# Ordering at the hand-over from weight folding and part staging to the attention pipeline in a hand-synchronised decoder layer

A Trainium2 kernel in raw Bass, reviewed for correctness before it was run.

## The reference

~~~python
import numpy as np
import jax
import jax.numpy as jnp
def _softmax(x, axis=-1):
    return jax.nn.softmax(x, axis=axis)
def _gelu(x):
    return jax.nn.gelu(x, approximate=True)
def _silu(x):
    return jax.nn.silu(x)
def _sigmoid(x):
    return jax.nn.sigmoid(x)
def _layernorm(x, axis=-1, eps=1e-05):
    m = jnp.mean(x, axis=axis, keepdims=True)
    v = jnp.var(x, axis=axis, keepdims=True)
    return (x - m) / jnp.sqrt(v + eps)
def _scatter_add(tgt, idx, src, axis=0):
    return tgt.at[idx].add(src)
def _segment_sum(src, seg, n):
    return jax.ops.segment_sum(src, seg, n)
kernel_name = 'mk_decoder_postln_d1_seqx_r4_4f0264'
def setup_inputs(seed: int=0):
    np.random.seed(seed)
    _w = jnp.asarray
    def _rec_inputs():
        import jax
        import jax.numpy as jnp
        _rk = jax.random.key(seed)
        x = 7.22e-05 + 1 * jax.random.normal(jax.random.fold_in(_rk, 1), (1, 2048, 256), jnp.float32)
        _lenS = 2048 - jax.random.randint(jax.random.fold_in(_rk, 7), (1,), 0, max(1, 2048 // 4) + 1, jnp.int32)
        _lenS2 = 1601 - jax.random.randint(jax.random.fold_in(_rk, 8), (1,), 0, max(1, 1601 // 4) + 1, jnp.int32)
        _ctx_1024P = jax.random.normal(jax.random.fold_in(_rk, 11), (1, 16, 256), jnp.float32)
        _ctx_1024c = jax.random.dirichlet(jax.random.fold_in(_rk, 511), 0.3 * jnp.ones((16,), jnp.float32), (1, 1601))
        _ctx_1024t = jnp.einsum('bsk,bkd->bsd', _ctx_1024c, _ctx_1024P)
        _ctx_1024t = _ctx_1024t * jax.lax.rsqrt(jnp.mean(jnp.square(_ctx_1024t)) + 1e-12) * 0.953939
        ctx_1024 = 4.13588e-05 + 0.999923 * (_ctx_1024t + 0.3 * jax.random.normal(jax.random.fold_in(_rk, 611), (1, 1601, 256), jnp.float32))
        return (x, ctx_1024)
    x, ctx_1024 = _rec_inputs()
    def _L0_attn_setup():
        import jax, jax.numpy as jnp
        import numpy as np
        EMBED_DIM = 256
        NUM_HEADS = 16
        HEAD_DIM = EMBED_DIM // NUM_HEADS
        key = jax.random.key(seed)
        k1, k2, k3 = jax.random.split(key, 3)
        inputs = jax.random.normal(k1, (4, 512, EMBED_DIM), dtype=jnp.float32)
        rotation_params = jax.random.normal(k2, (NUM_HEADS, HEAD_DIM), dtype=jnp.float32)
        entangle_params = jax.random.normal(k3, (NUM_HEADS, HEAD_DIM), dtype=jnp.float32)
        return {'inputs': inputs, 'rotation_params': rotation_params, 'entangle_params': entangle_params}
    _L0_attn_all = _L0_attn_setup()
    _L0_attn_in = {k: v for k, v in _L0_attn_all.items() if k in ('rotation_params', 'entangle_params')}
    del _L0_attn_all
    def _L0_xattn_setup():
        import math
        import jax, jax.numpy as jnp
        import numpy as np
        H = 16
        D_MODEL = 256
        DK = D_MODEL // H
        K_FACTOR = 2
        def _time_delay_agg_inference(v, corr):
            B, _, _, L = v.shape
            top_k = min(int(K_FACTOR * math.log(L)), L)
            mean_value = jnp.mean(corr, axis=(1, 2))
            weights, delay = jax.lax.top_k(mean_value, top_k)
            tmp_corr = jax.nn.softmax(weights, axis=-1)
            idx = (delay[:, :, None] + jnp.arange(L)) % L
            gathered = jnp.take_along_axis(v[:, None], idx[:, :, None, None, :], axis=-1)
            return jnp.einsum('bk,bkhdl->bhdl', tmp_corr, gathered)
        key = jax.random.key(seed)
        ks = jax.random.split(key, 11)
        B, L, D = (4, 512, D_MODEL)
        s = 1.0 / math.sqrt(D)
        return {'queries': jax.random.normal(ks[0], (B, L, D), jnp.float32), 'keys': jax.random.normal(ks[1], (B, L, D), jnp.float32), 'values': jax.random.normal(ks[2], (B, L, D), jnp.float32), 'Wq': jax.random.normal(ks[3], (D, H * DK), jnp.float32) * s, 'bq': jnp.zeros((H * DK,), jnp.float32), 'Wk': jax.random.normal(ks[4], (D, H * DK), jnp.float32) * s, 'bk': jnp.zeros((H * DK,), jnp.float32), 'Wv': jax.random.normal(ks[5], (D, H * DK), jnp.float32) * s, 'bv': jnp.zeros((H * DK,), jnp.float32), 'Wo': jax.random.normal(ks[6], (H * DK, D), jnp.float32) * s, 'bo': jnp.zeros((D,), jnp.float32)}
    _L0_xattn_all = _L0_xattn_setup()
    _L0_xattn_in = {k: v for k, v in _L0_xattn_all.items() if k in ('Wq', 'bq', 'Wk', 'bk', 'Wv', 'bv', 'Wo', 'bo')}
    del _L0_xattn_all
    def _L0_ffn_setup():
        import jax, jax.numpy as jnp
        import numpy as np
        B, S, IN, OUT = (4, 2048, 256, 256)
        EPS = 1e-06
        def _xla_quantized_matmul(x2d, weight_q, weight_scale):
            amax = jnp.max(jnp.abs(x2d), axis=-1, keepdims=True)
            x_scale = jnp.maximum(amax, EPS) / 127.0
            x_q = jnp.clip(jnp.round(x2d / x_scale), -128, 127).astype(jnp.int8)
            acc = jax.lax.dot_general(x_q, weight_q, (((1,), (1,)), ((), ())), preferred_element_type=jnp.int32)
            return acc.astype(jnp.float32) * x_scale * weight_scale[None, :]
        key = jax.random.key(seed)
        k1, k2, k3, k4 = jax.random.split(key, 4)
        x = jax.random.normal(k1, (B, S, IN), dtype=jnp.float32)
        weight_q = jax.random.randint(k2, (OUT, IN), -128, 128, dtype=jnp.int32).astype(jnp.int8)
        weight_scale = jax.random.uniform(k3, (OUT,), dtype=jnp.float32, minval=0.001, maxval=0.01)
        bias = jax.random.normal(k4, (OUT,), dtype=jnp.float32) * 0.01
        return {'x': x, 'weight_q': weight_q, 'weight_scale': weight_scale, 'bias': bias}
    _L0_ffn_all = _L0_ffn_setup()
    _L0_ffn_in = {k: v for k, v in _L0_ffn_all.items() if k in ('weight_q', 'weight_scale', 'bias')}
    del _L0_ffn_all
    return {'x': x, 'ctx_1024': ctx_1024, 'L0_attn_rotation_params': _L0_attn_in['rotation_params'], 'L0_attn_entangle_params': _L0_attn_in['entangle_params'], 'L0_xattn_Wq': _L0_xattn_in['Wq'], 'L0_xattn_bq': _L0_xattn_in['bq'], 'L0_xattn_Wk': _L0_xattn_in['Wk'], 'L0_xattn_bk': _L0_xattn_in['bk'], 'L0_xattn_Wv': _L0_xattn_in['Wv'], 'L0_xattn_bv': _L0_xattn_in['bv'], 'L0_xattn_Wo': _L0_xattn_in['Wo'], 'L0_xattn_bo': _L0_xattn_in['bo'], 'L0_ffn_weight_q': _L0_ffn_in['weight_q'], 'L0_ffn_weight_scale': _L0_ffn_in['weight_scale'], 'L0_ffn_bias': _L0_ffn_in['bias']}
def reference(x, ctx_1024, L0_attn_rotation_params, L0_attn_entangle_params, L0_xattn_Wq, L0_xattn_bq, L0_xattn_Wk, L0_xattn_bk, L0_xattn_Wv, L0_xattn_bv, L0_xattn_Wo, L0_xattn_bo, L0_ffn_weight_q, L0_ffn_weight_scale, L0_ffn_bias):
    import jax
    import jax.numpy as jnp
    def _L0_attn_ref(inputs, rotation_params, entangle_params):
        import jax, jax.numpy as jnp
        import numpy as np
        EMBED_DIM = 256
        NUM_HEADS = 16
        HEAD_DIM = EMBED_DIM // NUM_HEADS
        B, T, _ = inputs.shape
        x = inputs.reshape(B, T, NUM_HEADS, HEAD_DIM).transpose(0, 2, 1, 3)
        q = x * rotation_params[None, :, None, :]
        k = x * entangle_params[None, :, None, :]
        v = x
        scale = 1.0 / np.sqrt(HEAD_DIM).astype(np.float32)
        attn_scores = jnp.einsum('bhid,bhjd->bhij', q, k) * scale
        attn_weights = jax.nn.softmax(attn_scores, axis=-1)
        out = jnp.einsum('bhij,bhjd->bhid', attn_weights, v)
        out = out.transpose(0, 2, 1, 3).reshape(B, T, EMBED_DIM)
        return out
    def _L0_xattn_ref(queries, keys, values, Wq, bq, Wk, bk, Wv, bv, Wo, bo):
        import math
        import jax, jax.numpy as jnp
        import numpy as np
        H = 16
        D_MODEL = 256
        DK = D_MODEL // H
        K_FACTOR = 2
        def _time_delay_agg_inference(v, corr):
            B, _, _, L = v.shape
            top_k = min(int(K_FACTOR * math.log(L)), L)
            mean_value = jnp.mean(corr, axis=(1, 2))
            weights, delay = jax.lax.top_k(mean_value, top_k)
            tmp_corr = jax.nn.softmax(weights, axis=-1)
            idx = (delay[:, :, None] + jnp.arange(L)) % L
            gathered = jnp.take_along_axis(v[:, None], idx[:, :, None, None, :], axis=-1)
            return jnp.einsum('bk,bkhdl->bhdl', tmp_corr, gathered)
        B, Lq, _ = queries.shape
        Lk = keys.shape[1]
        q = (queries @ Wq + bq).reshape(B, Lq, H, DK)
        k = (keys @ Wk + bk).reshape(B, Lk, H, DK)
        v = (values @ Wv + bv).reshape(B, Lk, H, DK)
        if Lq > Lk:
            pad = ((0, 0), (0, Lq - Lk), (0, 0), (0, 0))
            k = jnp.pad(k, pad)
            v = jnp.pad(v, pad)
        else:
            k = k[:, :Lq]
            v = v[:, :Lq]
        qt = jnp.transpose(q, (0, 2, 3, 1))
        kt = jnp.transpose(k, (0, 2, 3, 1))
        vt = jnp.transpose(v, (0, 2, 3, 1))
        qf = jnp.fft.rfft(qt)
        kf = jnp.fft.rfft(kt)
        c = qf.real * kf.real + 1j * -(qf.imag * kf.imag)
        corr = jnp.fft.irfft(c, n=Lq).astype(qt.dtype)
        agg = _time_delay_agg_inference(vt, corr)
        out = jnp.transpose(agg, (0, 3, 1, 2)).reshape(B, Lq, H * DK)
        return out @ Wo + bo
    def _L0_ffn_ref(x, weight_q, weight_scale, bias):
        import jax, jax.numpy as jnp
        import numpy as np
        B, S, IN, OUT = (4, 2048, 256, 256)
        EPS = 1e-06
        def _xla_quantized_matmul(x2d, weight_q, weight_scale):
            amax = jnp.max(jnp.abs(x2d), axis=-1, keepdims=True)
            x_scale = jnp.maximum(amax, EPS) / 127.0
            x_q = jnp.clip(jnp.round(x2d / x_scale), -128, 127).astype(jnp.int8)
            acc = jax.lax.dot_general(x_q, weight_q, (((1,), (1,)), ((), ())), preferred_element_type=jnp.int32)
            return acc.astype(jnp.float32) * x_scale * weight_scale[None, :]
        orig_shape = x.shape
        x2d = x.reshape(-1, orig_shape[-1])
        out = _xla_quantized_matmul(x2d, weight_q, weight_scale)
        out = out.reshape(*orig_shape[:-1], out.shape[-1])
        out = out + bias
        return out
    x = _layernorm(x + _L0_attn_ref(x, L0_attn_rotation_params, L0_attn_entangle_params), axis=-1)
    x = _layernorm(x + _L0_xattn_ref(x, ctx_1024, ctx_1024, L0_xattn_Wq, L0_xattn_bq, L0_xattn_Wk, L0_xattn_bk, L0_xattn_Wv, L0_xattn_bv, L0_xattn_Wo, L0_xattn_bo), axis=-1)
    x = _layernorm(x + _L0_ffn_ref(x, L0_ffn_weight_q, L0_ffn_weight_scale, L0_ffn_bias), axis=-1)
    return x
_drawn_inputs = setup_inputs
def setup_inputs(seed=0):
    import zlib
    import numpy as np
    out = dict(_drawn_inputs(seed))
    spreads = {'L0_xattn_bq': (0.0, 2.0),
     'L0_xattn_bk': (0.0, 0.1),
     'L0_xattn_bv': (0.0, 0.1),
     'L0_xattn_bo': (0.0, 0.1)}
    factors = {'L0_ffn_bias': 44.124}
    for name, (base, spread) in spreads.items():
        noise = np.random.default_rng([zlib.crc32(name.encode()), seed]).standard_normal(out[name].shape)
        drawn = base * np.exp(spread * noise) if base else spread * noise
        out[name] = jnp.asarray(drawn.astype(out[name].dtype))
    for name, factor in factors.items():
        out[name] = (out[name] * factor).astype(out[name].dtype)
    return out
~~~

## The kernel before

This version failed with a data race:

~~~text
PsumBankConflict: PSUM bank conflict (core 0): PE WRITE(ps) and the earlier Activation READ(ps) both use PSUM bank 3, partitions 0-31, and nothing orders them: the earlier instruction is Activation instruction #15 and engine PE is only synchronized with Activation instructions through #13. Two engines may not access one 2048-byte PSUM bank within the same 32-partition quadrant at the same time, reads included and whether or not their bytes overlap (here partitions 0-0 on Activation and 0-127 on PE): the bank is one single-ported RAM per partition and the hardware does not arbitrate. On trn2 the NEFF runs to completion and NRT reports TRAINIUM_NC_ERROR_TYPE_PSUM_COLLISION (NRT_EXEC_COMPLETED_WITH_ERR, code 1004), a colliding read can return corrupted data and a colliding Activation or DVE write is mostly dropped; measured for every pairing of a PE write, an Activation read or write and a DVE read or write in one block, clean across quadrants and across banks. Order the two with a semaphore wait, or put them on different banks. (neuron-cc's scheduler fences such pairs, in a pass concourse does not run; Tile serializes the accesses to each PSUM bank.)
Prior Instruction I-4720 : ACT Activation out=[dt.float32@t85_133_set:[[1, 1], [1, 1]]] in=[dt.float32@ps_set+1540:[[4096, 1], [1, 1]], 0, 1, 0] func=ActivationFunctionType.Copy  update:S[fold_sb]++1
[cut]
~~~

Parts that the change does not touch are left out, as marked.

~~~python
from contextlib import ExitStack
import math
import numpy as np
import concourse.bass as bass
from concourse import mybir
P = 128
F32 = mybir.dt.float32
BF16 = mybir.dt.bfloat16
I32 = mybir.dt.int32
ALU = mybir.AluOpType
ACT = mybir.ActivationFunctionType
AX = mybir.AxisListType
L, D, H, DH = 2048, 256, 16, 16
NT = L // P
LC = 1601
NCT = (LC + P - 1) // P
CT = D // P
ROWS = 6 * DH
KROWS = ROWS + 3
RING = 4
LOOPS = 3
UNITS = 16
AHEAD = 19
CHUNK = 512
NF = 9
EPS = 1e-5
TOPK = int(2 * math.log(L))
NEG = -3.0e38
ROUND = 1.5 * 2.0 ** 23
C1, S1, R2 = math.cos(math.pi / 8), math.sin(math.pi / 8), math.sqrt(0.5)
K_PARTS = [(0, 3, 0), (48, 2, 0), (80, 1, 0)]
Q_PARTS = [(0, 1, 0), (16, 1, 0), (32, 1, 0), (48, 1, 1), (64, 1, 1), (80, 1, 2)]
LOADS = len(K_PARTS) + len(Q_PARTS)
# ... lines 34 to 56 left out
def decoder_layer(nc, A, out):
    ctx = ExitStack()
    base = (nc.sbuf_base + 31) // 32 * 32
    KB = 1024
# ... lines 61 to 64 left out
    O_X, O_Y, O_KV, O_KQ = 0, 16 * KB, 32 * KB, 64 * KB
    O_SP, O_P, O_OSB, O_V = 88 * KB, 120 * KB, 136 * KB, 140 * KB
# ... lines 67 to 127 left out
    gtmp = sb(O_OSB, [P, 2, 2, P])
    c_big = sb(O_OSB, [P, 8, D])
    z = sb(O_SP, [P, NF, 2, D])
    zs = sb(O_SP + 18 * KB, [P, 30, D])
    x2 = sb(O_Y, [P, NT, D])
    x2b = sb(O_KV, [P, NT, D])
    xq = sb(O_KV + 16 * KB, [P, 4, D])
    xqc = sb(O_KV + 20 * KB, [P, 4, D])
    xqb = sb(O_KV + 24 * KB, [P, NT, D], BF16)
    xqT = sb(O_KV + 32 * KB, [P, NT, D], BF16)
    y3 = sb(O_SP, [P, NT, D])
    x3 = sb(O_X, [P, NT, D])
    ps = ctx.enter_context(nc.psum_tensor("ps", [P, 8, CHUNK], F32))
    mx_ps = [ps[:, 0:2, :], ps[:, 2:4, :]]
    ex_ps = [ps[:, 4, :], ps[:, 5, :]]
    o_ps = [ps[:, 6 + n, :] for n in range(2)]
    out_t = [ps[:, 6 + n, 0:NT * 17].rearrange("p (s c d) -> p s c d", s=4, d=17) for n in range(2)]
    mt_ps = [ps[:, 6 + n, 384:448].bitcast(BF16) for n in range(2)]
    ks = nc.dram_tensor("k_parts", [3, D, L], BF16, kind="Internal").ap()
    qs = nc.dram_tensor("q_parts", [3, D, L], BF16, kind="Internal").ap()
    sems = {}
    def S(name):
        if name not in sems:
            sems[name] = ctx.enter_context(nc.semaphore(name))
        return sems[name]
    HALF = L // 2
    PIECES = [(0, 0, slice(0, HALF)), (1, 0, slice(0, HALF)), (0, 0, slice(HALF, L)), (1, 0, slice(HALF, L)),
              (0, 1, slice(0, L)), (1, 1, slice(0, L))]
    CTX_BANKS = (4, 5, 7)
    kq_loaded = [S(f"kq_loaded{b}") for b in range(RING)]
    m_rows = [S(f"m_rows{b}") for b in range(RING)]
    parts_out = [S(f"parts_out{c}") for c in range(CT)]
    SLOT_R = {0: 0, 8: 1, 4: 2, 2: 4, 6: 5, 1: 8, 7: 9, 3: 10, 5: 11}
    SLOT_I = {4: 3, 2: 6, 6: 7, 1: 12, 7: 13, 3: 14, 5: 15}
    F_ORDER = [0, 8, 4, 2, 6, 1, 7, 3, 5]
    block = ctx.enter_context(nc.Block())
    def load(sp, b, h):
        for r, n, m in K_PARTS:
            sp.dma_start(k_ring[b][r:r + DH * n, :], ks[m:m + n, bass.ds(h * DH, DH), :]).then_inc(kq_loaded[b], 16)
        for r, n, m in Q_PARTS:
            sp.dma_start(q_ring[b][r:r + DH * n, :], qs[m:m + n, bass.ds(h * DH, DH), :]).then_inc(kq_loaded[b], 16)
    def rows(sp, b, h):
        sp.wait_ge(S("mT_copied"), h + 1)
        sp.dma_start(q_ring[b][ROWS:KROWS, :].rearrange("p (t i) -> p t i", i=P), mT[:, :]).then_inc(m_rows[b], 16)
    @block.sync
    def _(sp):
        for n in range(2):
            sp.dma_start(xT[:, 0, HALF * n:HALF * n + HALF], A["xT"][0:P, HALF * n:HALF * n + HALF])\
              .then_inc(S(f"xT_in{n}"), 16)
        sp.dma_start(weights[:, :, :], A["weights"].rearrange("(g p) n -> p g n", p=P)).then_inc(S("weights_in"), 16)
        sp.dma_start(ctxT[:, :, :], A["ctxT"].rearrange("(c p) t -> p c t", p=P)).then_inc(S("ctx_in"), 16)
        sp.dma_start(xT[:, 1, :], A["xT"][P:2 * P, :]).then_inc(S("xT_in2"), 16)
        x_v = A["x"].rearrange("(n p) c -> p n c", p=P)
        for m in range(3):
            if m < 2:
                sp.wait_ge(S(f"part{m + 1}_ready"), 4)
            else:
                sp.wait_ge(S("part3_k"), 2)
            for r, n, first in K_PARTS:
                if first <= m < first + n:
                    sp.dma_start(k_ring[0][r + DH * m:r + DH * m + DH, :], parts[3 + m][0:DH, 0, :])\
                      .then_inc(S("first_loaded"), 16)
            if m == 2:
                sp.wait_ge(S("part3_q"), 2)
            for r, _, part in Q_PARTS:
                if part == m:
                    sp.dma_start(q_ring[0][r:r + DH, :], parts[m][0:DH, 0, :]).then_inc(S("first_loaded"), 16)
        def send_parts(c):
            for n in range(6):
                dst = ks if n >= 3 else qs
                sp.dma_start(dst[n % 3, c * P:(c + 1) * P, :], parts[n][:, c, :]).then_inc(parts_out[c], 16)
        send_parts(0)
        for i in range(4):
            sp.dma_start(x_sb[:, 4 * i:4 * i + 4, :], x_v[:, 4 * i:4 * i + 4, :]).then_inc(S("x_in"), 16)
        sp.wait_ge(parts_out[0], 96)
        load(sp, 1, 1)
        load(sp, 2, 2)
        sp.wait_ge(S("full_ready"), 6)
        load(sp, 3, 3)
        sp.wait_ge(S("part3_late"), 2)
        send_parts(1)
        rows(sp, 0, 0)
        sp.wait_ge(parts_out[1], 96)
        late = [(bo_b, "bo_b"), (ws_b, "ws_b"), (fb_b, "fb_b"), (sign, "tab_sign"), (w16, "tab_w16"), (e16, "tab_e16")]
        for t, name in late:
            sp.dma_start(t[:, :], A[name]).then_inc(S("late_in"), 16)
        sp.dma_start(wffn_words[:, :, :], A["wffnT"].bitcast(I32).rearrange("(c p) n -> p c n", p=P))\
          .then_inc(S("late_in"), 16)
        sp.wait_ge(S("kv_ps"), NCT)
        sp.wait_ge(S("csum_ready"), CT)
        sp.dma_start(tab_fwd[:, :, :, :], A["tab_fwd"]).then_inc(S("tabs_in"), 16)
        sp.dma_start(tab_inv[:, :, :, :], A["tab_inv"]).then_inc(S("tabs_in"), 16)
        def step(it, hb, more_rows, more_loads):
            h = it * RING + hb
            if more_rows:
                rows(sp, (hb + 1) % RING, h + 1)
            if more_loads:
                sp.wait_ge(S("quads_done"), (h + 1) * UNITS + 2)
                load(sp, hb % RING, h + RING)
        with sp.Fori(0, LOOPS) as it:
            for hb in range(RING):
                step(it, hb, True, True)
        for hb in range(H - LOOPS * RING):
            h = LOOPS * RING + hb
            step(LOOPS, hb, h + 1 < H, h + RING < H)
        o_v = out.rearrange("(n p) c -> p n c", p=P)
        for n in range(4):
            sp.wait_ge(S("x3_ready"), 4 * n + 4)
            sp.dma_start(o_v[:, 4 * n:4 * n + 4, :], x3[:, 4 * n:4 * n + 4, :]).then_inc(S("stored"), 16)
        sp.wait_ge(S("stored"), 64)
    @block.tensor
    def _(pe):
        pe.sem_inc(S("quads_done"), 2)
        pe.wait_ge(S("weights_in"), 16)
        pe.wait_ge(S("cols_in"), 16)
        for e in range(CT):
            for half, (wl, wr) in enumerate(((wkT, wqT), (wvT, wo))):
                for c in range(CT):
                    pe.matmul(ps[:, e, half * D:(half + 1) * D], wl[:, c, e * P:(e + 1) * P], wr[:, c, :],
                              start=(c == 0), stop=(c == CT - 1))
        for half, (bl, wr) in enumerate(((bkc, wqT), (bvc, wo))):
            for c in range(CT):
                pe.matmul(ps[0:1, 2, half * D:(half + 1) * D], bl[:, c:c + 1], wr[:, c, :],
                          start=(c == 0), stop=(c == CT - 1))
        for e in range(CT):
            for c in range(CT):
                pe.matmul(ps[:, 3, e:e + 1], wkT[:, c, e * P:(e + 1) * P], bqc[:, c:c + 1],
                          start=(c == 0), stop=(c == CT - 1))
        for c in range(CT):
            last = pe.matmul(ps[0:1, 3, 4:5], bkc[:, c:c + 1], bqc[:, c:c + 1], start=(c == 0), stop=(c == CT - 1))
        last.then_inc(S("fold_ps"), 1)
        pe.wait_ge(S("ones_set"), 1)
        pe.wait_ge(S("fold_sb"), 3)
        pe.matmul(ps[:, 6, :], ones_row[0:1, :], bias_row[0:1, :], start=True, stop=True).then_inc(S("fold_ps"), 1)
        def context(n):
            t, half, c = n // 4, n // 2 % 2, n % 2
            if n == 0:
                pe.wait_ge(S("ctx_in"), 16)
            if n % 4 == 0 and t >= 3:
                pe.wait_ge(S("kv_sb"), t - 2)
            m = min(P, LC - t * P)
            last = pe.matmul(ps[0:m, CTX_BANKS[t % 3], half * D:(half + 1) * D], ctxT[:, c, t * P:t * P + m],
                             ab[:, c, half * D:(half + 1) * D], start=(c == 0), stop=(c == CT - 1))
            if n % 4 == 3:
                last.then_inc(S("kv_ps"), 1)
        def maxima(b, half, tile, use):
            pe.wait_ge(S("mx_free"), use + 1)
            for n in range(2):
                k0 = half * 1024 + n * CHUNK
                last = pe.matmul(mx_ps[half][:, n, :], q_ring[b][0:ROWS, tile * P:(tile + 1) * P],
                                 k_ring[b][0:ROWS, k0:k0 + CHUNK], start=True, stop=True)
            last.then_inc(S("mx_ready"), 1)
        def turn_maxima(h, bank):
            pe.wait_ge(S("split_ready"), h + 1)
            pe.transpose(mt_ps[bank], msplit[:, :, :].rearrange("p m t -> p (m t)"), identb[:, :])\
              .then_inc(S("mT_ready"), 1)
        def exponents(b, c, j, e):
            pe.wait_ge(S("probs_ready"), e + 1)
            pe.matmul(ex_ps[c % 2], k_ring[b][0:KROWS, j * P:(j + 1) * P],
                      q_ring[b][0:KROWS, c * CHUNK:(c + 1) * CHUNK], start=True, stop=True).then_inc(S("scores_ready"), 1)
        def values(it, n):
            hb, j = n // UNITS, n % UNITS
            if j == 0:
                pe.wait_ge(S("mT_copied"), it * RING + hb + 1)
            pe.wait_ge(S("probs_ready"), (it * (RING * UNITS) + n) * 4 + 6)
            for c in range(4):
                last = pe.matmul(o_ps[hb % 2][32 * c:32 * c + 32, :], v_ring[hb % RING][:, j, :],
                                 probs[4 * (n % 2) + c][:, :], start=(j == 0), stop=(j == UNITS - 1))
            last.then_inc(S("quads_done"), 1)
        def turn_out(h, bank):
            pe.wait_ge(S("o_copied"), h + 1)
            for s in range(4):
                last = pe.matmul(out_t[bank][:, s, :, :], o_sb[bank][:, s * P:(s + 1) * P], sel[:, :],
                                 start=True, stop=True)
            last.then_inc(S("outt_ready"), 1)
        done = 0
        for use in range(2 * AHEAD):
            g, half = use // 2, use % 2
            if use == 0:
                pe.wait_ge(S("first_loaded"), 16 * 12)
            if g == UNITS and half == 0:
                pe.wait_ge(kq_loaded[1], 16 * LOADS)
            maxima(g // UNITS, half, g % UNITS, use)
            while done < 4 * NCT and done * (2 * AHEAD) < (use + 1) * 4 * NCT:
                context(done)
                done += 1
            if use == 2 * UNITS + 1:
                pe.wait_ge(S("consts_in"), 32)
                pe.wait_ge(S("fold_sb"), 6)
                turn_maxima(0, 0)
        pe.wait_ge(S("kv_sb"), NCT)
        pe.wait_ge(S("v_set"), RING)
        pe.wait_ge(S("k_ones"), RING)
        def heads(it, count, end):
            for n in range(count * UNITS):
                hb, j = n // UNITS, n % UNITS
                b, h = hb % RING, it * RING + hb
                g = n + AHEAD
                mb, tile, use = g // UNITS % RING, g % UNITS, (it * (RING * UNITS) + g) * 2
                e = it * (RING * UNITS * 4) + 4 * n
                if j == 0:
                    pe.wait_ge(m_rows[b], (it + hb // RING) * 16 + 16)
                    pe.wait_ge(S("v_ready"), h + 1)
                exponents(b, 0, j, e)
                exponents(b, 1, j, e + 1)
                if n:
                    values(it, n - 1)
                exponents(b, 2, j, e + 2)
                exponents(b, 3, j, e + 3)
                if j == 1 and hb:
                    turn_out(h - 1, (hb - 1) % 2)
                if j == 13 and (hb + 1) * UNITS < end:
                    pe.wait_ge(S("attn_ready"), h)
                    turn_maxima(h + 1, (hb + 1) % 2)
                if g < end:
                    if tile == 0:
                        nth = it + g // UNITS // RING + (1 if mb else 0)
                        pe.wait_ge(kq_loaded[mb], nth * (16 * LOADS))
                    maxima(mb, 0, tile, use)
                    maxima(mb, 1, tile, use + 1)
            values(it, count * UNITS - 1)
            turn_out(it * RING + count - 1, (count - 1) % 2)
        with pe.Fori(0, LOOPS) as it:
            heads(it, RING, 1 << 30)
        heads(LOOPS, H - LOOPS * RING, (H - LOOPS * RING) * UNITS)
        def forward(src, f, re, im):
            yr = src[:, SLOT_R[f], :]
            odd = f not in (0, 8)
            pe.matmul(re, tab_fwd[:, f, 0, :], yr, start=True, stop=not odd)
            if odd:
                pe.matmul(re, tab_fwd[:, f, 2, :], src[:, SLOT_I[f], :], start=False, stop=True)
            last = pe.matmul(im, tab_fwd[:, f, 1, :], yr, start=True, stop=not odd)
            if odd:
                last = pe.matmul(im, tab_fwd[:, f, 0, :], src[:, SLOT_I[f], :], start=False, stop=True)
            return last
        pe.wait_ge(S("tabs_in"), 32)
        pe.wait_ge(S("kvy_ready"), 1)
        pe.wait_ge(S("mx_free"), 2 * H * UNITS + 2)
        pe.wait_ge(S("csum_ready"), CT)
        for c in range(CT):
            last = pe.matmul(ps[0:1, 3, 0:1], csum[:, c:c + 1], gvec[:, c:c + 1], start=(c == 0), stop=(c == CT - 1))
        last.then_inc(S("fold_ps"), 1)
        for n, f in enumerate(F_ORDER):
            if n == 1:
                pe.wait_ge(S("fold_sb"), 7)
            if n >= 2:
                pe.wait_ge(S("kvf_sb"), 3 * (n - 1))
            b = 2 * (n % 2)
            forward(kvy, f, ps[:, b, :], ps[:, b + 1, :]).then_inc(S("kvf_ps"), 1)
        pe.wait_ge(S("probs_ready"), H * 64 + 2)
        pe.wait_ge(S("attn_ready"), H)
        for n, f in enumerate(F_ORDER):
            pe.wait_ge(S("y1_ready" if f % 2 else "y1_even"), 1)
            if f in (2, 6):
                pe.wait_ge(S("y1_two"), 1)
            if n >= 4:
                pe.wait_ge(S("prod_done"), 2 * (n - 3))
            b = 4 + n % 4
            forward(y1, f, ps[:, b, 0:D], ps[:, b, D:2 * D]).then_inc(S("x1f_ps"), 1)
        pe.wait_ge(S("rj_ready"), 4)
        pe.wait_ge(S("kvf_sb"), 3 * NF)
        for f in range(NF):
            o = ps[:, 0, 2 * f:2 * f + 2]
            pe.matmul(o, tab_inv[:, f, 0, :], rj[:, f, 0:2], start=True, stop=False)
            last = pe.matmul(o, tab_inv[:, f, 1, :], rj[:, f, 2:4], start=False, stop=True)
        last.then_inc(S("u_ps"), 1)
        pe.wait_ge(S("u_sb"), 1)
        pe.transpose(ps[0:18, 1, 0:P], u_sb[:, :], ident[:, :]).then_inc(S("u_ps"), 1)
        pe.wait_ge(S("u_sb"), 2)
        for t in range(16):
            last = pe.matmul(ps[0:1, 2 + t // 4, t % 4 * P:t % 4 * P + P], w16[:, t:t + 1], uT[:, :],
                             start=True, stop=True)
        last.then_inc(S("corr_ps"), 1)
        pe.wait_ge(S("w_ready"), 1)
        pe.wait_ge(S("e16_ready"), 1)
        for t in range(16):
            last = pe.matmul(ps[:, 0, 0:18], w_row[0:1, t * P:(t + 1) * P], e16s[0:1, 18 * t:18 * t + 18],
                             start=(t == 0), stop=(t == 15))
        last.then_inc(S("h_ps"), 1)
        pe.wait_ge(S("h_sb"), 3)
        for f in range(NF):
            o = ps[:, 1, 2 * f:2 * f + 2]
            pe.matmul(o, tab_fwd[:, f, 0, :], hh[:, f, 0:2], start=True, stop=False)
            last = pe.matmul(o, tab_fwd[:, f, 1, :], hh[:, f, 2:4], start=False, stop=True)
        last.then_inc(S("h_ps"), 1)
        pe.wait_ge(S("corr_sb"), 1)
        for n, f in enumerate(F_ORDER):
            pe.wait_ge(S("g_ready"), 2 * (n + 1))
            if n >= 6:
                pe.wait_ge(S("z_sb"), n - 5)
            w = D if f in (0, 8) else 2 * D
            o = ps[:, 2 + n % 6, 0:w]
            if f in (0, 8):
                pe.matmul(o, gtab[:, f, 0, :], spec[:, f, 2, :], start=True, stop=False)
                last = pe.matmul(o, gtab[:, f, 1, :], spec[:, f, 3, :], start=False, stop=True)
            else:
                pe.matmul(o, gtab[:, f, 0, :], spec[:, f, 2:4, :].rearrange("p a c -> p (a c)"), start=True, stop=False)
                last = pe.matmul(o, gtab[:, f, 1, :], spec[:, f, 3:5, :].rearrange("p a c -> p (a c)"),
                                 start=False, stop=True)
            last.then_inc(S("z_ps"), 1)
        pe.wait_ge(S("wffn_ready"), 1)
        pe.wait_ge(S("z_sb"), NF)
        def product(t):
            pe.wait_ge(S("xqT_sb"), t + 1)
            if t >= 4:
                pe.wait_ge(S("y3_made"), t - 3)
            for c in range(CT):
                last = pe.matmul(ps[:, 4 + t % 4, 0:D], xqT[:, t, c * P:(c + 1) * P], wffn[:, c, :],
                                 start=(c == 0), stop=(c == CT - 1))
            last.then_inc(S("ffn_ps"), 1)
        for t in range(NT):
            pe.wait_ge(S("xqb_ready"), t + 1)
            if t >= 4:
                pe.wait_ge(S("xqT_sb"), t - 3)
            for c in range(CT):
                last = pe.transpose(ps[:, t % 4, 64 * c:64 * (c + 1)].bitcast(BF16), xqb[:, t, c * P:(c + 1) * P],
                                    identb[:, :])
            last.then_inc(S("xqT_ps"), 1)
            if t:
                product(t - 1)
        product(NT - 1)
    @block.scalar
    def _(act):
        act.sem_inc(S("probs_ready"), 2)
        act.dma_start(cols[:, :], A["cols"]).then_inc(S("cols_in"), 16)
        act.dma_start(select[:, :], A["tab_select"]).then_inc(S("consts_in"), 16)
        def part(m, n):
            kq, c, r = PIECES[n]
            if m == 0:
                act.wait_ge(S("full_ready"), n + 1)
            elif n < 4:
                act.wait_ge(S("rest_ready"), n + 1)
            else:
                act.wait_ge(S("rest_late"), n - 3)
            act.activation(parts[3 * kq + m][:, c, r], full[kq][:, r], ACT.Copy).then_inc(S(f"part{m + 1}_ready"), 1)
        for m in range(2):
            for n in range(4):
                part(m, n)
        act.wait_ge(S("fold_ps"), 1)
        act.activation(bias_row[0:1, :], ps[0:1, 2, :], ACT.Copy).then_inc(S("fold_sb"), 1)
        for e in range(CT):
            act.activation(ab[:, e, :], ps[:, e, :], ACT.Copy).then_inc(S("fold_sb"), 1)
        act.activation(gvec[:, :], ps[:, 3, 0:2], ACT.Copy).then_inc(S("fold_sb"), 1)
        act.activation(bb[0:1, :], ps[0:1, 3, 4:5], ACT.Copy).then_inc(S("fold_sb"), 1)
        act.wait_ge(S("fold_ps"), 2)
        act.activation(bias_b[:, :], ps[:, 6, :], ACT.Copy).then_inc(S("fold_sb"), 1)
        act.wait_ge(S("consts_in"), 16)
        act.activation(identb[:, :], ident[:, :], ACT.Copy).then_inc(S("consts_in"), 16)
        for t in range(NCT):
            if t in (3, 5):
                part((t - 3) // 2, 4)
                part((t - 3) // 2, 5)
            if t == 9:
                act.wait_ge(S("ctx_in"), 16)
                for c in range(CT):
                    if c:
                        act.wait_ge(S("csum_ready"), c)
                    act.activation(sum_junk[:, :], ctxT[:, c, :], ACT.Copy, accum_out=csum[:, c:c + 1])\
                       .then_inc(S("csum_ready"), 1)
            n = min(P, LC - t * P)
            act.wait_ge(S("kv_ps"), t + 1)
            if t == NCT - 1:
                act.wait_ge(S("kv_zero"), 1)
            act.activation(kv[0:n, t, :], ps[0:n, CTX_BANKS[t % 3], :], ACT.Copy).then_inc(S("kv_sb"), 1)
        def copy_turned(h, bank, sent):
            act.wait_ge(S("mT_ready"), h + 1)
            if sent:
                act.wait_ge(*sent)
            act.activation(mT[:, :], mt_ps[bank][0:3 * NT, :], ACT.Copy).then_inc(S("mT_copied"), 1)
        copy_turned(0, 0, None)
        def exps(it, n, r):
            e = it * (RING * UNITS * 4) + 4 * n + r
            act.wait_ge(S("scores_ready"), e + 1)
            if r == 0:
                act.wait_ge(S("quads_done"), it * (RING * UNITS) + n + 1)
            act.activation(probs[4 * (n % 2) + r][:, :], ex_ps[r % 2], ACT.Exp).then_inc(S("probs_ready"), 1)
        def copy_out(h, bank):
            act.wait_ge(S("quads_done"), (h + 1) * UNITS + 2)
            act.activation(o_sb[bank][:, :], o_ps[bank], ACT.Copy).then_inc(S("o_copied"), 1)
        def heads(it, count, end):
            for n in range(count * UNITS):
                hb, j = n // UNITS, n % UNITS
                h = it * RING + hb
                exps(it, n, 0)
                exps(it, n, 1)
                if j == 14 and (hb + 1) * UNITS < end:
                    copy_turned(h + 1, (hb + 1) % 2, (m_rows[hb % RING], (it + hb // RING) * 16 + 16))
                exps(it, n, 2)
                exps(it, n, 3)
                if j == 0 and hb:
                    copy_out(h - 1, (hb - 1) % 2)
            copy_out(it * RING + count - 1, (count - 1) % 2)
        with act.Fori(0, LOOPS) as it:
            heads(it, RING, 1 << 30)
        heads(LOOPS, H - LOOPS * RING, (H - LOOPS * RING) * UNITS)
        act.wait_ge(S("fold_ps"), 3)
        act.activation(extra[0:1, :], ps[0:1, 3, 0:1], ACT.Copy).then_inc(S("fold_sb"), 1)
        for n, f in enumerate(F_ORDER):
            act.wait_ge(S("kvf_ps"), n + 1)
            b = 2 * (n % 2)
            for m in range(2):
                act.activation(spec[:, f, m:m + 3:2, :], ps[:, b + m, :].rearrange("p (a c) -> p a c", a=2), ACT.Copy)\
                   .then_inc(S("kvf_sb"), 1)
            act.activation(spec[:, f, 4, :], ps[:, b, D:2 * D], ACT.Copy, scale=-1.0).then_inc(S("kvf_sb"), 1)
        act.wait_ge(S("u_ps"), 1)
        act.activation(u_sb[:, :], ps[:, 0, 0:18], ACT.Copy).then_inc(S("u_sb"), 1)
        act.wait_ge(S("u_ps"), 2)
        act.activation(uT[:, :], ps[0:18, 1, 0:P], ACT.Copy).then_inc(S("u_sb"), 1)
        act.wait_ge(S("corr_ps"), 1)
        act.activation(c_row[0:1, :], ps[0:1, 2:6, :], ACT.Copy).then_inc(S("corr_sb"), 1)
        act.wait_ge(S("nmax_ready"), 1)
        act.activation(e_row[0:1, :], c_row[0:1, :], ACT.Exp, bias=nmax[0:1, :]).then_inc(S("e_ready"), 1)
        act.wait_ge(S("hf_sb"), 2)
        for n, f in enumerate(F_ORDER):
            if n >= 2:
                act.wait_ge(S("g_ready"), 2 * (n - 1))
            act.activation(gtmp[:, n % 2, :, :], tab_inv[:, f, :, :], ACT.Copy, scale=hf[:, f, 0:1])\
               .then_inc(S("g_tmp"), 1)
        for n, f in enumerate(F_ORDER):
            act.wait_ge(S("z_ps"), n + 1)
            w = 1 if f in (0, 8) else 2
            act.activation(z[:, f, 0:w, :], ps[:, 2 + n % 6, 0:w * D].rearrange("p (a c) -> p a c", a=w), ACT.Copy)\
               .then_inc(S("z_sb"), 1)
        def copy_xqT(t):
            act.wait_ge(S("xqT_ps"), t + 1)
            act.activation(xqT[:, t, :], ps[:, t % 4, 0:P].bitcast(BF16), ACT.Copy).then_inc(S("xqT_sb"), 1)
        for t in range(NT):
            act.wait_ge(S("xinv_ready"), t // 4 + 1)
            if t >= 4:
                act.wait_ge(S("xqc_ready"), t - 3)
            act.activation(xq[:, t % 4, :], x2[:, t, :], ACT.Copy, bias=ROUND, scale=xinv[:, t:t + 1])\
               .then_inc(S("xq_ready"), 1)
            if t >= 2:
                copy_xqT(t - 2)
        copy_xqT(NT - 2)
        copy_xqT(NT - 1)
    @block.gpsimd
    def _(pool):
        chain = [0]
        def link(ins):
            chain[0] += 1
            ins.then_inc(S("pool_chain"), 1)
            pool.wait_ge(S("pool_chain"), chain[0])
        def tt(o, a, b, op):
            return pool.tensor_tensor(o, a, b, op)
        def scaled(o, a, by):
            return pool.tensor_scalar(o, a, by, None, ALU.mult)
        pool.memset(ones_row[:, :], 1.0).then_inc(S("ones_set"), 1)
        pool.memset(kv[:, NCT - 1:NT, :], 0.0).then_inc(S("kv_zero"), 1)
        for n in (0, 2):
            r = PIECES[n][2]
            pool.wait_ge(S("part2_ready"), n + 1)
            tt(parts[2][:, 0, r], full[0][:, r], parts[1][:, 0, r], ALU.subtract).then_inc(S("part3_q"), 1)
        pool.wait_ge(S("part3_q"), 2)
        link(pool.memset(k_ring[2][ROWS:KROWS, :], 1.0))
        pool.sem_inc(S("k_ones"), 1)
        pool.wait_ge(S("full_ready"), 6)
        for b in range(RING):
            pool.memset(v_ring[b][:, :, 16:17], 1.0)
            pool.memset(v_ring[b][:, :, 17:32], 0.0).then_inc(S("v_set"), 1)
        for n in (4, 5):
            kq, c, r = PIECES[n]
            pool.wait_ge(S("part1_ready"), n + 1)
            tt(full[kq][:, r], full[kq][:, r], parts[3 * kq][:, c, r], ALU.subtract).then_inc(S("rest_late"), 1)
        for n in (4, 5):
            kq, c, r = PIECES[n]
            pool.wait_ge(S("rest_late"), n - 3)
            pool.wait_ge(S("part2_ready"), n + 1)
            tt(parts[3 * kq + 2][:, c, r], full[kq][:, r], parts[3 * kq + 1][:, c, r], ALU.subtract)\
                .then_inc(S("part3_late"), 1)
        pool.wait_ge(S("x_in"), 64)
        def take_values(h):
            if h >= RING:
                pool.wait_ge(S("quads_done"), (h - RING + 1) * UNITS + 2)
            pool.tensor_copy(v_ring[h % RING][:, :, 0:DH], x_sb[:, :, h * DH:(h + 1) * DH]).then_inc(S("v_ready"), 1)
        def residual(h):
            pool.wait_ge(S("attn_ready"), h + 1)
            tt(y_sb[:, :, h * DH:(h + 1) * DH], attn[h % RING][:, :, :], x_sb[:, :, h * DH:(h + 1) * DH], ALU.add)\
                .then_inc(S("attn_used"), 1)
        def even_side(x, y, s):
            link(tt(s[:, 0:4, :], y[:, 0:4, :], y[:, 4:8, :], ALU.add))
            link(tt(s[:, 4:8, :], y[:, 0:4, :], y[:, 4:8, :], ALU.subtract))
            link(tt(s[:, 8:10, :], s[:, 0:2, :], s[:, 2:4, :], ALU.add))
            link(tt(y[:, 2:4, :], s[:, 0:2, :], s[:, 2:4, :], ALU.subtract))
            link(tt(y[:, 0, :], s[:, 8, :], s[:, 9, :], ALU.add))
            link(tt(y[:, 1, :], s[:, 8, :], s[:, 9, :], ALU.subtract))
            link(tt(s[:, 8, :], s[:, 5, :], s[:, 7, :], ALU.subtract))
            link(tt(s[:, 9, :], s[:, 5, :], s[:, 7, :], ALU.add))
        def kv_dft():
            x, y, s = kv, kvy, kv
            for c in range(CT):
                pool.wait_ge(parts_out[c], 96)
            link(tt(y[:, 0:8, :], x[:, 0:8, :], x[:, 8:16, :], ALU.add))
            yield
            link(tt(y[:, 8:16, :], x[:, 0:8, :], x[:, 8:16, :], ALU.subtract))
            yield
            even_side(x, y, s)
            link(scaled(s[:, 8:10, :], s[:, 8:10, :], R2))
            link(tt(y[:, 4, :], s[:, 4, :], s[:, 8, :], ALU.add))
            link(tt(y[:, 5, :], s[:, 4, :], s[:, 8, :], ALU.subtract))
            link(tt(y[:, 6, :], s[:, 9, :], s[:, 6, :], ALU.add))
            link(tt(y[:, 7, :], s[:, 9, :], s[:, 6, :], ALU.subtract))
            yield
            for t in range(3):
                link(tt(s[:, t, :], y[:, 9 + t, :], y[:, 15 - t, :], ALU.subtract))
                link(tt(s[:, 3 + t, :], y[:, 9 + t, :], y[:, 15 - t, :], ALU.add))
            link(pool.tensor_copy(s[:, 14, :], y[:, 8, :]))
            link(pool.tensor_copy(s[:, 15, :], y[:, 12, :]))
            yield
            for side, b0, p in ((0, 14, 0), (1, 15, 3)):
                link(scaled(s[:, 6, :], s[:, p + 1, :], R2))
                link(tt(s[:, 7, :], s[:, b0, :], s[:, 6, :], ALU.add))
                if side == 0:
                    link(tt(s[:, 8, :], s[:, b0, :], s[:, 6, :], ALU.subtract))
                else:
                    link(tt(s[:, 8, :], s[:, 6, :], s[:, b0, :], ALU.subtract))
                ca, cb = (C1, S1) if side == 0 else (S1, C1)
                link(scaled(s[:, 9, :], s[:, p, :], ca))
                link(scaled(s[:, 10, :], s[:, p + 2, :], cb))
                link(tt(s[:, 9, :], s[:, 9, :], s[:, 10, :], ALU.add))
                link(scaled(s[:, 10, :], s[:, p, :], cb))
                link(scaled(s[:, 11, :], s[:, p + 2, :], ca))
                link(tt(s[:, 10, :], s[:, 10, :], s[:, 11, :], ALU.subtract))
                o = 8 + 4 * side
                link(tt(y[:, o, :], s[:, 7, :], s[:, 9, :], ALU.add))
                link(tt(y[:, o + 2, :], s[:, 8, :], s[:, 10, :], ALU.add))
                if side == 0:
                    link(tt(y[:, o + 1, :], s[:, 7, :], s[:, 9, :], ALU.subtract))
                    link(tt(y[:, o + 3, :], s[:, 8, :], s[:, 10, :], ALU.subtract))
                else:
                    link(tt(y[:, o + 1, :], s[:, 9, :], s[:, 7, :], ALU.subtract))
                    link(tt(y[:, o + 3, :], s[:, 10, :], s[:, 8, :], ALU.subtract))
                yield
            pool.memset(expo[:, :], -0.5).then_inc(S("kvy_ready"), 1)
        for h in range(RING):
            take_values(h)
        pool.wait_ge(S("v_ready"), RING)
        link(pool.memset(k_ring[3][ROWS:KROWS, :], 1.0))
        pool.sem_inc(S("k_ones"), 1)
        pool.wait_ge(S("kv_sb"), NCT)
        for t in range(NCT):
            n = min(P, LC - t * P)
            ins = tt(kv[0:n, t, :], kv[0:n, t, :], bias_b[0:n, :], ALU.add)
        link(ins)
        pool.sem_inc(S("attn_used"), RING)
        work = kv_dft()
        for h in range(H):
            next(work, None)
            residual(h)
            if h + RING < H:
                take_values(h + RING)
# ... lines 679 to 693 left out
        Z = lambda f: z[:, f, 1, :]
        t_ = lambda n: zs[:, 16 + n, :]
        F1, F2, A1, A2, B1, B2, T1, T2, T3 = (t_(n) for n in (7, 8, 9, 10, 11, 12, 13, 6, 5))
        O = {1: t_(0), 2: t_(1), 3: t_(2), 4: t_(3), 5: t_(4), 6: t_(6), 7: t_(5)}
# ... lines 698 to 732 left out
    def _(dve):
# ... lines 734 to 881 left out
        dve.wait_ge(S("prod_done"), 2 * NF)
        dve.wait_ge(S("fold_sb"), 7)
        link(dve.scalar_tensor_tensor(extra[:, :], bb[:, :], float(LC), extra[:, :], ALU.mult, ALU.add))
        link(dve.scalar_tensor_tensor(ri[0:1, 0, 0:1], extra[:, :], float(L), ri[0:1, 0, 0:1], ALU.mult, ALU.add))
# ... lines 886 to 918 left out
        R = lambda f: z[:, f, 0, :]
        tt = lambda o, a, b, op: dve.tensor_tensor(o, a, b, op)
        E = [zs[:, n, :] for n in range(9)]
# ... lines 922 to 1003 left out
def kernel(**inputs):
# ... lines 1005 to 1022 left out
    handles = {k: nc.dram_tensor(k, v.shape, mybir.dt.from_np(v.dtype), kind="ExternalInput").ap()
               for k, v in arrays.items()}
    result = nc.dram_tensor("layer_out", [L, D], F32, kind="ExternalOutput").ap()
# ... lines 1026 to 1029 left out
~~~

## The change

The kernel folds the cross-attention weights and biases in PSUM banks 0 to 3. It then reuses those banks for the score maxima of the self-attention. The revision makes the tensor engine wait until the scalar engine has copied all five fold results out before the first maxima matmul. It also makes the scalar engine wait until the second half of the split q/k parts has been stored to DRAM before it starts writing softmax probabilities.

~~~diff
--- before.py
+++ after.py
@@ -304,8 +304,9 @@
         for use in range(2 * AHEAD):
             g, half = use // 2, use % 2
             if use == 0:
                 pe.wait_ge(S("first_loaded"), 16 * 12)
+                pe.wait_ge(S("fold_sb"), 5)
             if g == UNITS and half == 0:
                 pe.wait_ge(kq_loaded[1], 16 * LOADS)
             maxima(g // UNITS, half, g % UNITS, use)
             while done < 4 * NCT and done * (2 * AHEAD) < (use + 1) * 4 * NCT:
@@ -494,8 +495,9 @@
             if sent:
                 act.wait_ge(*sent)
             act.activation(mT[:, :], mt_ps[bank][0:3 * NT, :], ACT.Copy).then_inc(S("mT_copied"), 1)
         copy_turned(0, 0, None)
+        act.wait_ge(parts_out[1], 96)
         def exps(it, n, r):
             e = it * (RING * UNITS * 4) + 4 * n + r
             act.wait_ge(S("scores_ready"), e + 1)
             if r == 0:
~~~

## The check

The check is the build for the chip, then a run in the instruction-level simulator with its race detector on. The run must end, and the outputs must be finite and agree with the reference within bounds. The ways it can end:

A. it passes
B. a data race: two accesses to the same memory (SBUF, PSUM or DRAM) that nothing orders, a PSUM bank conflict among them
C. a semaphore race: a wait that different increments can meet, or an increment or clear that is not ordered with a wait and can change what the wait sees
D. deadlock or hang: instructions wait on each other for ever, whether the build finds the cycle, the simulator stops, or the run times out
E. NaN or inf turns up in an output or on the way
F. wrong values: finite, but they differ from the reference by more than the check allows
G. a read of memory that was never written or still holds another tile's data, or an access out of bounds
H. the build refuses the kernel: no space, an operand or instruction that the hardware rules do not allow, or a check of the builder such as low-precision accumulation
I. the chip stops the program with an error

## The review, before the run

**Banks 0–3, fold to maxima.** PE writes `ab` into banks 0 and 1, the bias row into bank 2, and `gvec` and `bb` into bank 3. ACT reads them in the order `bias_row` (fold_sb 1), `ab` (2, 3), `gvec` (4), `bb` (5). The old wait, `pe.wait_ge(S("fold_sb"), 3)`, left both bank 3 reads open. The reported race is exactly that: ACT #15 is `bb`, and PE was synchronised only through #13.

With `fold_sb` at 5 before use 0, every ACT read of banks 0–3 precedes `maxima`. Only ACT increments `fold_sb`, so no other increment can meet the wait. ACT reaches 5 without needing anything later from PE: its next wait is `fold_ps` 2, which PE has already issued. No cycle arises.

**Bank 6.** `bias_b` is read at fold_sb 6. `turn_maxima(0, 0)`, the next writer, sits behind `pe.wait_ge(S("fold_sb"), 6)`. Safe.

**Banks 4, 5, 7.** `context` reuses a bank at t with `kv_sb` at t-2, so the read of t-3 is done. `exponents` and head 1's use of bank 7 come after `kv_sb` NCT. Safe.

**Main loop, banks 6 and 7.**
- `values` waits `mT_copied` h+1.
- `turn_out` waits `o_copied`.
- `turn_maxima(h+1)` waits `attn_ready` h, so the previous transposed output in that bank has been read.
- The four column groups of `values` lie in separate quadrants, so `start=True` in one does not clear another (the Trainium skill, "PSUM — Partial Sum Buffer").

**Bank 3, second use.** The `csum`·`gvec` matmul waits `mx_free` 514 = 2·16·16 + 2. Bank 3 is written again at n == 1, behind `fold_sb` 7. Safe.

**`probs` over `parts`.** Six parts of CT·L bf16 are 48 KB, which equals the span from `O_SP` (88 KB) to `O_OSB` (136 KB). It is likely that `probs` at `O_P` lies over `parts[4]` and `parts[5]`.
- `rows(sp, 0, 0)` is issued before `sp.wait_ge(parts_out[1], 96)`, so `m_rows` alone did not order the stores before `probs`. The new ACT wait does.
- 96 is 6 DMAs × 16, the full count.
- `parts_out[0]` is covered because SP waited on it before `send_parts(1)`.
- The `first_loaded` copies are covered through PE's wait for 192 and then `mT_ready`.

**Deadlock at that wait.** `send_parts(1)` needs `part3_late` 2, which needs `part2_ready` 6 and `rest_late` 2. ACT produces its share at t == 3 and t == 5, before the new wait. SP issues the stores before it waits in `rows`. `copy_turned(0, 0, None)` comes before the new wait, so `rows` can also proceed. No cycle.

**`kvy` over the other parts.** Pool waits both `parts_out` semaphores. It also waits `kv_sb` NCT, which lies behind PE's `first_loaded` wait. Safe.

**Ring counts.** Ring 0 has no `kq_loaded` for head 0, and `nth` adds one only for nonzero `mb`, which matches. `probs_ready` 4n+6 is the initial 2 plus 4(n+1). `quads_done` n+1 with its initial 2 gives two probability sets. All agree at the boundary from the rolled loop to the last four heads.

**DRAM parts.** Heads 1–7 read c = 0, after `parts_out[0]`. Heads 8 and up are loaded after SP's own `parts_out[1]` wait.

**Late phase.** The x1f banks wait `prod_done` 2(n-3), the z banks wait `z_sb` n-5, and the FFN banks wait `y3_made` t-3. Each matches its rotation.

**Numerics.** The change alters no arithmetic. The bias is added only to the 65 valid rows of the last context tile, as the zero padding requires. `extra` shifts only the DC term, a constant over delays, which leaves the top-k choice and its softmax unchanged.

**Least trust.** The SBUF overlays in the omitted allocation lines deserve it, `sum_junk` written at t == 9 in particular. If that tile lay over `parts` or `full`, it would race with Pool's late part work or the c = 1 stores. The shown report stops at the start of the maxima, so it says nothing about ordering further on. Nothing visible is left unordered.

Chances: A 0.64, B 0.19, C 0.03, D 0.04, E 0.01, F 0.05, G 0.02, H 0.01, I 0.01.

Forecast: A.

## The result

The version passed the check.

## Why

**Bank 3 between the fold and the maxima.** This place has a before and an after. The earlier version stopped on a PE write to bank 3 against an Activation read. The read's input is `ps_set+1540`, and 1540 = 3·512 + 4, which is `ps[0:1, 3, 4:5]`, the copy into `bb`. That copy carries the fifth `fold_sb` increment: `bias_row` is 1, the two `ab` copies are 2 and 3, `gvec` is 4 and `bb` is 5.

PE's only earlier wait on `fold_sb` was `pe.wait_ge(S("fold_sb"), 3)`. The message says the same in instruction numbers: the read is #15 and PE was synchronised through #13. The maxima reach bank 3 through `mx_ps[1]`, which is `ps[:, 2:4, :]`. The new line `pe.wait_ge(S("fold_sb"), 5)` stands before `maxima` at use 0, so all five reads of banks 0–3 come first. A count of 4 would order `gvec` and still leave `bb` open (not run).

**No cycle from that wait.** ACT makes all five copies behind the single `act.wait_ge(S("fold_ps"), 1)`. Its next fold wait, `fold_ps` 2, is met by a matmul that PE issues before the new line. A count of 6 would also be reachable (not run). A count of 7 would hang, because that increment is the `extra` copy after all heads (not run).

**Stores of the parts against the probabilities.** The new `act.wait_ge(parts_out[1], 96)` stands before the first `exps`. `send_parts(1)` issues six DMAs of 16 each, so 96 is the full count. In the earlier code the first-head path passed through `rows(sp, 0, 0)`, which SP issues before its own `sp.wait_ge(parts_out[1], 96)`. So `m_rows` did not show that the stores had finished reading `parts`. The wait puts those stores' reads before the first probabilities, wherever `probs` overlaps `parts`. `O_P` at 120 KB lies inside the span from `O_SP` to `O_OSB`, and six parts of 8 KB would fill those 48 KB.

**Position of that wait.** The stores need `part3_late` 2. Pool needs `part2_ready` 5 and 6 for it, and ACT supplies these in the context loop at t == 5, with `part1_ready` 5 and 6 at t == 3. The new wait comes after that loop and after `copy_turned(0, 0, None)`. Placed ahead of t == 5, it would make ACT wait for stores that wait for ACT (not run).

**The rest of the rotation.** The change leaves these counts alone, and the passing run exercised them:
- `context` waits `kv_sb` t-2 over three banks.
- `exponents` starts from `probs_ready` 2 over two banks.
- `exps` starts from `quads_done` 2 over two probability sets.
- Bank 3 is reused for `csum` only after `mx_free` 514 and is rewritten only after `fold_sb` 7.

**Not settled.** Both waits were added together, and the earlier run stopped at the bank conflict. No run shows whether the second wait was necessary. The placement of `parts` and `probs` rests on sizes and offsets, since the allocation lines are not printed. The pass does not show how close the values came to the bounds.

## On a chip

The Trainium skill, "ScalarE: Activation LUTs", gives measured `exp` errors of up to 165 ULP; nothing shown says how much room the bounds leave for that. The simulator's race detector reported no unordered pair in this run, but nothing shown here was run on a chip.

## The review in hindsight

The forecast was right. The deciding step was counting the `fold_sb` increments one by one and matching them to the message: "ACT #15 is `bb`, and PE was synchronised only through #13." That showed 5 to be the smallest sufficient count.

The second deciding step was tracing the supply of `parts_out[1]` back through `part3_late` to ACT's own work at t == 3 and t == 5, ahead of the new wait. That closed the deadlock suspicion.

The largest remaining chance, 0.19 on a race, was placed on overlays such as `sum_junk`, whose addresses are not printed. That was a fair reserve, and the run has now closed it. The review also read the earlier report correctly as saying nothing about ordering after the first maxima. No real flaw stands out.

## What to carry to other kernels

When a PSUM bank passes from one phase to another, list every access of that bank by other engines in the old phase and check that the new phase's waits reach the last one on each engine, one-element reads included. The conflict is per bank and 32-partition quadrant, so a read of one column on one partition is enough.

After adding a wait, trace the awaited increments back to the engine that now waits. Everything that engine supplies to them must stand before the wait in its own stream.

A race report names one unordered pair and says nothing about the code after it, so the next hand-overs need the same count.
